# A change to a kernel

A Trainium2 kernel in raw Bass. Each change is traced through the code before it is run; then its result is given, and at the end why.

## The inputs

From the reference program:

~~~python
kernel_name = 'mk_xattn_ffn_d1_seqx_r8_46d9ff'
~~~

The reference program's inputs, by name, type and shape:

~~~text
x: float32 [64, 64, 128]
ctx_2048: float32 [64, 64, 256]
mask_BxS2_fk1: float32 [64, 64]
L0_xattn_W_src: float32 [256, 256]
L0_xattn_b_src: float32 [256]
L0_xattn_W_tgt: float32 [128, 128]
L0_xattn_b_tgt: float32 [128]
L0_xattn_W_out: float32 [128, 256]
L0_xattn_b_out: float32 [128]
L0_ffn_w_gate: float32 [352, 128]
L0_ffn_w_up: float32 [352, 128]
L0_ffn_w_down: float32 [128, 352]
~~~

## The kernel

This version passes the check below. Parts that the changes do not touch are left out, as marked.

~~~python
from contextlib import ExitStack
import concourse.bass as bass
from concourse import mybir
F32 = mybir.dt.float32
BF16 = mybir.dt.bfloat16
ALU = mybir.AluOpType
ACT = mybir.ActivationFunctionType
AX = mybir.AxisListType
P = 128
B, S, D = 64, 64, 128
C = 256
I = 352
H, HD = 8, 16
BLK = 16
TILES = 4
GT = TILES * P
NG = B * S // GT
PAIRS = H // 2
IP = 384
# ... lines 20 to 32 stand in the diff
    for k in range(2):
        step(k // 2, k % 2)
    with eng.Fori(1, NG // 2) as h:
        for par in range(2):
            step(h, par)
    for k in range(NG, NG + 2):
        step(k // 2, k % 2)
def run_lagged(eng, step, after_first=None):
    step(0, 0)
    if after_first:
        after_first()
    for k in range(1, 3):
        step(k // 2, k % 2)
    with eng.Fori(1, NG // 2 - 1) as h:
        step(h, 1)
        step(h + 1, 0)
    for k in range(NG - 1, NG + 3):
# ... lines 50 to 56 stand in the diff
        def bank(name):
            return ctx.enter_context(nc.psum_tensor(name, [P, 512], F32))
        def sem(name):
            return ctx.enter_context(nc.semaphore(name))
        def sems(name, n=2):
            return [sem(f"{name}{i}") for i in range(n)]
        ident = sb("ident", [P, P])
        sel = sb("sel", [2, 2, S], BF16)
        minus_half = sb("minus_half", [P, TILES])
# ... lines 66 to 75 stand in the diff
        xq_all = sb("xq_all", [P, NG * TILES, D])
        cT = [sb(f"cT{s}", [P, 2, GT]) for s in range(2)]
        mask_bc = [sb(f"mask_bc{s}", [P, GT]) for s in range(2)]
        mask_b = [sb(f"mask_b{s}", [2, TILES, S]) for s in range(2)]
        neg_mask = [sb(f"neg_mask{s}", [2, TILES, S], BF16) for s in range(2)]
        st1, mv1 = sb("st1", [P, TILES, 6]), sb("mv1", [P, TILES, 2])
        ve1, rs1 = sb("ve1", [P, TILES]), sb("rs1", [P, TILES])
        xn = sb("xn", [P, TILES, D])
        xnT = [sb(f"xnT{s}", [P, GT]) for s in range(2)]
        q_m = [sb(f"q_m{s}", [P, GT]) for s in range(2)]
        kf = [sb(f"kf{s}", [P, GT]) for s in range(2)]
        k_bd = [sb(f"k_bd{s}", [P, H, GT]) for s in range(2)]
        val = [sb(f"val{s}", [P, TILES, 2, PAIRS, 2 * HD]) for s in range(2)]
        mx = [sb(f"mx{i}", [P, H]) for i in range(2)]
        neg_mx = [sb(f"neg_mx{i}", [P, H]) for i in range(2)]
        prob = [sb(f"prob{j}", [P, H * S]) for j in range(TILES)]
        den = [sb(f"den{i}", [P, H]) for i in range(2)]
        rden = [sb(f"rden{i}", [P, H]) for i in range(2)]
        probT = [sb(f"probT{i}", [P, PAIRS, P]) for i in range(2)]
        updT = sb("updT", [P, GT])
# ... lines 96 to 108 stand in the diff
        ah = [sb(f"ah{i}", [P, I]) for i in range(2)]
        uh = [sb(f"uh{i}", [P, I]) for i in range(2)]
        rh = [sb(f"rh{i}", [P, I]) for i in range(2)]
# ... lines 112 to 119 stand in the diff
        g_bank, u_bank, ht_bank, t_bank, d_bank = banks[0:2], banks[2:4], banks[4:6], banks[6], banks[7]
        held = {n: sem(f"held_{n}") for n in ("sp", "pool", "dve")}
# ... lines 122 to 128 stand in the diff
            sem(n) for n in ("stat1", "aggr1", "var1", "rstd1", "xn_ok", "xb_ok", "nm_ok"))
# ... lines 130 to 141 stand in the diff
        out_tiles = out.rearrange("(n p) d -> p n d", p=P)
        cT_halves = ctxT.rearrange("(c p) t -> p c t", p=P)
        mask_tiles = mask.rearrange("(n b) s -> b n s", b=2)
        def tiles(g, n=TILES, j=0):
# ... lines 146 to 148 left out
        def _(sp):
            def load(h, par):
                g, s = h * 2 + par, par
                if past(g - 1):
                    sp.wait_ge(xn_ok, g - 1)
                    sp.sem_inc(held["sp"], 1)
                sp.dma_start(x_all[:, tiles(g), :], x_tiles[:, tiles(g), :]).then_inc(ld_x[s], 16)
                if past(g - 1):
                    sp.wait_ge(pe_v, g - 1)
                    sp.sem_inc(held["sp"], 1)
                if past(g - 1):
                    sp.wait_ge(pe_k, g - 1)
                    sp.sem_inc(held["sp"], 1)
                sp.dma_start(cT[s][:, :, :], cT_halves[:, :, bass.ds(g * GT, GT)]).then_inc(ld_c[s], 16)
                if past(g - 1):
                    sp.wait_ge(qm_ok, g - 1)
                    sp.sem_inc(held["sp"], 1)
                if past(g - 1):
                    sp.wait_ge(nm_ok, g - 1)
                    sp.sem_inc(held["sp"], 1)
                sp.dma_start(mask_bc[s][:, :],
                             mask_rows[:, bass.ds(g * GT, GT)].to_broadcast([P, GT])).then_inc(ld_m[s], 16)
                sp.dma_start(mask_b[s][:, :, :], mask_tiles[:, tiles(g), :]).then_inc(ld_m[s], 16)
            def spread_k(h, par):
                g, s = h * 2 + par, par
                sp.wait_ge(kf_ok, g + 1)
                sp.sem_inc(held["sp"], 1)
# ... lines 176 to 181 stand in the diff
                sp.dma_start(dst, src).then_inc(s, 16)
# ... lines 183 to 200 stand in the diff
                    if not isinstance(g1, int) or g1 + 1 < NG:
                        load_next(h, par)
                    spread_k(h, par)
            def load_next(h, par):
                load(h + par, 1 - par)
            for k in range(2):
                attn_step(0, k)
            with sp.Fori(1, NG // 2 - 1) as h:
                for par in range(2):
                    attn_step(h, par)
            for k in range(NG - 2, NG):
                attn_step(k // 2, k % 2)
            def xq_load(h, par):
                g, s = h * 2 + par, par
                sp.wait_ge(xq_ok, g + 2)
                sp.sem_inc(held["sp"], 1)
                if past(g - 1):
                    sp.wait_ge(pe_T, g - 1)
                    sp.sem_inc(held["sp"], 1)
                sp.dma_start(xqs[s][:, :, :], xq_all[:, tiles(g), :]).then_inc(ld_q[s], 16)
            def store(h, par):
                g, s = h * 2 + par, par
                sp.wait_ge(yo_ok, g + 1)
                sp.sem_inc(held["sp"], 1)
                sp.dma_start(out_tiles[:, tiles(g), :], y_out[s][:, :, :]).then_inc(out_d[s], 16)
            for k in range(4):
                xq_load(k // 2, k % 2)
            with sp.Fori(2, NG // 2) as h:
# ... lines 229 to 231 left out
            for k in range(NG - 4, NG):
                store(k // 2, k % 2)
            for s in range(2):
                sp.wait_ge(out_d[s], 16 * (NG // 2) + 16)
        @block.gpsimd
        def _(pool):
            pool.sem_inc(y2_ok, 1)
            pool.sem_inc(xq_ok, 1)
            nc.gpsimd.memset(ident[:, :], 0.0).then_inc(c_zero, 1)
            nc.gpsimd.memset(sel[:, :, :], 0.0).then_inc(c_zero, 1)
            nc.gpsimd.memset(minus_half[:, :], -0.5).then_inc(c_zero, 1)
            pool.wait_ge(c_zero, 3)
            nc.gpsimd.affine_select(out=ident[:, :], in_=ident[:, :], compare_op=ALU.not_equal, fill=1.0,
# ... lines 245 to 259 stand in the diff
            def mask_rows_of(h, par):
                g, s = h * 2 + par, par
                pool.wait_ge(ld_m[s], (h + 1) * 32)
                if past((g - 1) * TILES):
                    pool.wait_ge(pe_sb, (g - 1) * TILES)
                pool.sem_inc(held["pool"], 1)
                nc.gpsimd.tensor_scalar(neg_mask[s][:, :, :], mask_b[s][:, :, :], BIG, -BIG,
                                        ALU.mult, ALU.add).then_inc(nm_ok, 1)
            def y_of(g):
                pool.wait_ge(iv2_ok, g + 1)
                if past(g):
                    pool.wait_ge(r2_ok, g + 1)
                nc.gpsimd.tensor_tensor(y2[:, :, :], xn2[:, :, :],
                                        iv2[:, :].unsqueeze(2).to_broadcast([P, TILES * NB_X, BLK]),
                                        ALU.mult).then_inc(y2_ok, 1)
            def xq_of(g):
                pool.wait_ge(r2_ok, g + 2)
                nc.gpsimd.tensor_tensor(xq_all[:, tiles(g), :].rearrange("p t (n k) -> p (t n) k", k=BLK),
                                        r2[:, :, :],
                                        sc2[:, :].unsqueeze(2).to_broadcast([P, TILES * NB_X, BLK]),
                                        ALU.mult).then_inc(xq_ok, 1)
            def normalise_probs(n, j):
                pool.wait_ge(rd_ok, n + 1)
                p3 = prob[j][:, :].rearrange("p (h s) -> p h s", h=H)
                nc.gpsimd.tensor_tensor(p3, p3, rden[j % 2][:, :].unsqueeze(2).to_broadcast([P, H, S]),
                                        ALU.mult).then_inc(pn_ok, 1)
            def attn_step(h, par):
                g1 = h * 2 + par
                g2, g4 = g1 - 1, g1 - 3
                for j in range(TILES):
                    if lagged(g2, g2 * TILES + j - 1):
                        normalise_probs(g2 * TILES + j - 1, (j - 1) % TILES)
                    if j == 0 and on(g4):
                        rstd(var2, ve2, rstd2, rs2, g4)
                    if j == 1 and on(g1 + 1):
                        rstd(var1, ve1, rstd1, rs1, g1 + 1)
                    if j == 1 and on(g1):
                        mask_rows_of(h, par)
                    if j == 2 and on(g4):
                        y_of(g4)
                    if j == 3 and on(g1 + 1):
# ... lines 301 to 309 stand in the diff
                    pool.wait_ge(rh_ok, n - 1)
                nc.gpsimd.tensor_tensor(yh[i][:, :].rearrange("p (n k) -> p n k", k=BLK),
                                        hh[i][:, :].rearrange("p (n k) -> p n k", k=BLK),
                                        ivh[i][:, :].unsqueeze(2).to_broadcast([P, NB_H, BLK]),
                                        ALU.mult).then_inc(yh_ok, 1)
            def hq_tile(n, j):
# ... lines 316 to 319 left out
                nc.gpsimd.tensor_tensor(hq[i][:, 0:I].rearrange("p (n k) -> p n k", k=BLK),
                                        rh[i][:, :].rearrange("p (n k) -> p n k", k=BLK),
                                        sch[j][:, :].unsqueeze(2).to_broadcast([P, NB_H, BLK]),
                                        ALU.mult).then_inc(hq_ok, 1)
# ... lines 324 to 333 left out
        def _(act):
            def xnT_evac(g, s):
                act.wait_ge(pe_xnT, g + 1)
                if past(g - 1):
# ... lines 338 to 347 stand in the diff
                    act.wait_ge(pe_av, (g - 1) * TILES)
                act.wait_ge(v_zero, 2)
                vp = w0[:, :].rearrange("r (t p e d) -> r t p e d", t=TILES, p=PAIRS, e=2)
                for b in range(2):
                    for e in range(2):
                        last = nc.scalar.copy(val[s][64 * e:64 * e + 64, :, b, :, HD * e:HD * (e + 1)],
                                              vp[64 * b:64 * b + 64, :, :, e, :])
                last.then_inc(v_sb, 1)
            def exp(n, j):
# ... lines 357 to 362 left out
                for hd in range(H):
                    last = nc.scalar.activation(prob[j][:, hd * S:(hd + 1) * S], sb_bank[i][:, hd * S:(hd + 1) * S],
                                                ACT.Exp, bias=neg_mx[i][:, hd:hd + 1], scale=float(HD) ** -0.5,
                                                accum_out=den[i][:, hd:hd + 1])
                last.then_inc(p_ok, 1)
            def updT_evac(g, s):
# ... lines 369 to 375 stand in the diff
                    act.wait_ge(pe_av, n - 1)
                nc.scalar.copy(probT[i][:, :, :].rearrange("p a t -> p (a t)"), pt_bank[i][:, :]).then_inc(pT_sb, 1)
            def y2_abs(g):
                act.wait_ge(y2_ok, g + 2)
# ... lines 380 to 386 stand in the diff
                for j in range(TILES):
                    if lagged(g2, g2 * TILES + j - 2):
                        probT_evac(g2 * TILES + j - 2, j % 2)
                    if on(g1) and j == 0:
                        xnT_evac(g1, par)
# ... lines 392 to 394 left out
                        exp(g2 * TILES + j, j)
                    if on(g1) and j == 0:
                        k_evac(g1, h, par)
                    if on(g1) and j == 2:
# ... lines 399 to 409 stand in the diff
                    act.wait_ge(pe_gu, (g - 1) * TILES)
                nc.scalar.copy(xqT[s][:, :], t_bank[:, :]).then_inc(xqT_sb, 1)
            def silu(n, i):
                act.wait_ge(pe_gu, n + 1)
                if past(n - 1):
                    act.wait_ge(h_ok, n - 1)
                nc.scalar.activation(sg[i][:, :], g_bank[i][:, 0:I], ACT.Silu).then_inc(sg_ok, 1)
            def h_abs(n, i):
                act.wait_ge(yh_ok, n + 1)
                if past(n - 1):
                    act.wait_ge(rh_ok, n - 1)
                nc.scalar.activation(ah[i][:, :], yh[i][:, :], ACT.Abs, scale=MAGIC).then_inc(ah_ok, 1)
            def hT_evac(n, i):
# ... lines 423 to 425 left out
                nc.scalar.copy(hT[i][:, :, :].rearrange("p c t -> p (c t)"), ht_bank[i][:, 0:IP]).then_inc(hT_sb, 1)
# ... lines 427 to 441 left out
            with act.Fori(1, NG // 2 - 1) as h:
                for par in range(2):
                    ffn_step(h, par)
            for k in range(NG - 2, NG + 1):
                ffn_step(k // 2, k % 2)
        @block.vector
# ... lines 448 to 455 stand in the diff
                    last = nc.vector.bn_stats(st[:, j, :], x_all[:, tiles(g, 1, j), :].rearrange("p a d -> p (a d)"))
                last.then_inc(ok, 1)
            def aggregate(g, st, mv, ve, st_ok, ag_ok, ok):
                dve.wait_ge(st_ok, g + 1)
                dve.sem_inc(held["dve"], 1)
                for j in range(TILES):
                    last = nc.vector.bn_aggr(mv[:, j, :], st[:, j, :])
                last.then_inc(ag_ok, 1)
                dve.wait_ge(ag_ok, g + 1)
                nc.vector.tensor_scalar(ve[:, :], mv[:, :, 1], EPS, None, ALU.add).then_inc(ok, 1)
            def normalise(g, mv, rs, rs_ok, dst, ok):
                dve.wait_ge(rs_ok, g + 1)
                for j in range(TILES):
                    last = nc.vector.tensor_scalar(dst(j), x_all[:, tiles(g, 1, j), :].rearrange("p a d -> p (a d)"),
                                                   mv[:, j, 0:1], rs[:, j:j + 1], ALU.subtract, ALU.mult)
                last.then_inc(ok, 1)
# ... lines 472 to 478 left out
                    dve.wait_ge(pe_xnT, g)
                normalise(g, mv1, rs1, rstd1, lambda j: xn[:, j, :], xn_ok)
            def q_masked(g, h, s):
                dve.wait_ge(pe_q, g + 1)
# ... lines 483 to 489 stand in the diff
                dve.wait_ge(xb_ok, g + 1)
                xs = x_all[:, tiles(g), :]
                nc.vector.tensor_tensor(xs, w0[:, :].rearrange("p (t d) -> p t d", t=TILES), xs, ALU.add).then_inc(x1_ok, 1)
            def x2_add(g):
                dve.wait_ge(pe_ou, g + 2)
                dve.wait_ge(x1_ok, g + 1)
                xs = x_all[:, tiles(g), :]
                nc.vector.tensor_tensor(xs, w1[:, :].rearrange("p (t d) -> p t d", t=TILES), xs, ALU.add).then_inc(x2_ok, 1)
            def row_max(n, i):
                dve.wait_ge(pe_sb, n + 1)
                nc.vector.tensor_reduce(mx[i][:, :], sb_bank[i][:, :].rearrange("p (h s) -> p h s", h=H),
                                        AX.X, ALU.max).then_inc(mx_ok, 1)
# ... lines 502 to 504 left out
                nc.vector.tensor_scalar(neg_mx[i][:, :], mx[i][:, :], -float(HD) ** -0.5, None, ALU.mult).then_inc(nmx_ok, 1)
            def row_sum(n, i):
# ... lines 507 to 509 left out
                nc.vector.reciprocal(rden[i][:, :], den[i][:, :]).then_inc(rd_ok, 1)
            def s3_scale(g):
                if past(g):
                    dve.wait_ge(y2_ok, g + 1)
                normalise(g, mv2, rs2, rstd2,
                          lambda j: xn2[:, j * NB_X:(j + 1) * NB_X, :].rearrange("p n k -> p (n k)"), xn2_ok)
                dve.wait_ge(xn2_ok, g + 1)
                nc.vector.tensor_reduce(am2[:, :], xn2[:, :, :], AX.X, ALU.max,
                                        apply_absolute_value=True).then_inc(am2_ok, 1)
# ... lines 519 to 529 stand in the diff
                    dve.wait_ge(r2_ok, g + 1)
                nc.vector.scalar_tensor_tensor(out=u2[:, :, :], in0=a2[:, :, :], scalar=FLOOR * MAGIC, in1=y2[:, :, :],
                                               op0=ALU.max, op1=ALU.add).then_inc(u2_ok, 1)
                dve.wait_ge(u2_ok, g + 1)
                if past(g):
# ... lines 535 to 565 stand in the diff
                for j in range(TILES):
                    n = g2 * TILES + j
                    if on(g2):
                        row_max(n, j % 2)
                    if lagged(g2, n - 1):
                        row_sum(n - 1, (j - 1) % 2)
                    if j == 0 and on(g1 + 1):
                        s0_stats(h + par, 1 - par)
                    if j == 1 and on(g1):
                        q_masked(g1, h, par)
                    if j == 1 and on(g4):
                        s3_scale(g4)
                    if j == 2 and on(g1 + 1):
                        s0_apply(g1 + 1)
                    if j == 3 and on(g4):
                        s3_round(g4)
                    if j == 3 and on(g1):
                        x1_add(g1)
                    if j == 3 and on(g3):
                        x2_add(g3)
                        s3_stats(g3)
            def s3_stats(g):
# ... lines 588 to 595 stand in the diff
                    dve.wait_ge(yh_ok, n - 1)
                nc.vector.tensor_tensor(hh[i][:, :], u_bank[i][:, 0:I], sg[i][:, :], ALU.mult).then_inc(h_ok, 1)
            def h_max(n, i):
                dve.wait_ge(h_ok, n + 1)
                nc.vector.tensor_reduce(amh[:, :], hh[i][:, :].rearrange("p (n k) -> p n k", k=BLK), AX.X, ALU.max,
                                        apply_absolute_value=True).then_inc(amh_ok, 1)
            def h_scales(n, j):
                i = j % 2
# ... lines 604 to 615 stand in the diff
                    dve.wait_ge(rh_ok, n - 1)
                nc.vector.scalar_tensor_tensor(out=uh[i][:, :], in0=ah[i][:, :], scalar=FLOOR * MAGIC, in1=yh[i][:, :],
                                               op0=ALU.max, op1=ALU.add).then_inc(uh_ok, 1)
            def h_round_down(n, i):
# ... lines 620 to 622 left out
                nc.vector.scalar_tensor_tensor(out=rh[i][:, :], in0=ah[i][:, :], scalar=FLOOR * MAGIC, in1=uh[i][:, :],
                                               op0=ALU.max, op1=ALU.subtract).then_inc(rh_ok, 1)
            def residual(h, par):
                g, s = h * 2 + par, par
                dve.wait_ge(pe_dn, (g + 1) * TILES)
                if not isinstance(h, int) or h > 0:
                    dve.wait_ge(out_d[s], h * 16 + 16)
                nc.vector.tensor_tensor(y_out[s][:, :, :], d_bank[:, :].rearrange("p (t d) -> p t d", t=TILES),
                                        x_all[:, tiles(g), :], ALU.add).then_inc(yo_ok, 1)
# ... lines 632 to 649 left out
        def _(pe):
            def xn_transpose(g):
                pe.wait_ge(xn_ok, g + 1)
                if past(g):
                    pe.wait_ge(x1_ok, g)
                for j in range(TILES):
# ... lines 656 to 661 stand in the diff
                for c in range(2):
                    last = nc.tensor.matmul(w1[:, :], wsT[:, c, 0:D], cT[s][:, c, :], start=(c == 0), stop=(c == 1))
                last.then_inc(pe_k, 1)
            def q_project(g, s):
                pe.wait_ge(xnT_sb, g + 1)
                nc.tensor.matmul(w0[:, :], wtT[:, :], xnT[s][:, :], start=True, stop=True).then_inc(pe_q, 1)
            def v_project(g, s):
                pe.wait_ge(qm_ok, g + 1)
                for j in range(TILES):
                    for c in range(2):
                        last = nc.tensor.matmul(w0[:, j * P:(j + 1) * P], cT[s][:, c, j * P:(j + 1) * P],
                                                wsT[:, c, D:2 * D], start=(c == 0), stop=(c == 1))
                last.then_inc(pe_v, 1)
            def out_x(g, s):
                pe.wait_ge(v_sb, g + 1)
                for j in range(TILES):
                    last = nc.tensor.matmul(w0[:, j * P:(j + 1) * P], xnT[s][:, j * P:(j + 1) * P], woT[:, 0, :],
                                            start=True, stop=True)
                last.then_inc(pe_ox, 1)
            def scores(g, h, j, s):
                n, i = g * TILES + j, j % 2
                if j == 0:
                    pe.wait_ge(qm_ok, g + 1)
                    pe.wait_ge(mv_k[s], 16 * H * h)
# ... lines 686 to 688 left out
                nc.tensor.matmul(sb_bank[i][:, :], sel[:, :, :].rearrange("r b s -> r (b s)"),
                                 neg_mask[s][:, j:j + 1, :].to_broadcast([2, H, S]), start=True, stop=False,
                                 skip_group_check=True)
                for b in range(2):
                    t = slice(j * P + b * S, j * P + (b + 1) * S)
                    last = nc.tensor.matmul(sb_bank[i][64 * b:64 * b + 64, :], q_m[s][:, t], k_bd[s][:, :, t],
                                            start=False, stop=True, skip_group_check=True)
                last.then_inc(pe_sb, 1)
            def prob_transpose(n, j):
# ... lines 698 to 701 left out
                for p in range(PAIRS):
                    last = nc.tensor.transpose(pt_bank[i][:, p * P:(p + 1) * P], prob[j][:, p * P:(p + 1) * P], ident[:, :])
                last.then_inc(pe_pt, 1)
            def attend(n, g, j, s):
                pe.wait_ge(pT_sb, n + 1)
                pe.wait_ge(v_sb, g + 1)
                if j == 0 and past(g - 1):
                    pe.wait_ge(updT_sb, g - 1)
                for b in range(2):
                    for p in range(PAIRS):
                        last = nc.tensor.matmul(av_bank[s][32 * p:32 * p + 32, j * P + b * S:j * P + (b + 1) * S],
# ... lines 713 to 718 stand in the diff
                    pe.wait_ge(kf_ok, g + 3)
                if past(g):
                    pe.wait_ge(x2_ok, g + 1)
                for j in range(TILES):
                    last = nc.tensor.matmul(w1[:, j * P:(j + 1) * P], updT[:, j * P:(j + 1) * P], woT[:, 1, :],
                                            start=True, stop=True)
# ... lines 725 to 731 stand in the diff
                h2 = h + par
                for j in range(TILES):
                    n = g2 * TILES + j
                    gl, jl, sl = (g2, j - 2, 1 - par) if j >= 2 else (g3, j + 2, par)
# ... lines 736 to 739 left out
                    if on(g1):
                        if j == 0:
                            xn_transpose(g1)
                            k_project(g1, h, par)
                        if j == 1:
                            q_project(g1, par)
                        if j == 2:
                            v_project(g1, par)
                    if on(g1) and j == 3:
# ... lines 749 to 770 stand in the diff
                    pe.wait_ge(xqT_sb, g)
                for j in range(TILES):
                    last = nc.tensor.transpose(t_bank[:, j * P:(j + 1) * P], xqs[s][:, j, :], ident[:, :])
                last.then_inc(pe_T, 1)
            def gate_up(g, j, s):
                n, i = g * TILES + j, j % 2
                if j == 0:
                    pe.wait_ge(xqT_sb, g + 1)
                if past(n - 1):
                    pe.wait_ge(h_ok, n - 1)
                for c, b in enumerate((g_bank[i], u_bank[i])):
                    last = nc.tensor.matmul(b[:, 0:I], xqT[s][:, j * P:(j + 1) * P], guT[:, c, :],
                                            start=True, stop=True)
                last.then_inc(pe_gu, 1)
            def h_transpose(n, i):
# ... lines 786 to 788 left out
                for c in range(3):
                    last = nc.tensor.transpose(ht_bank[i][:, c * P:(c + 1) * P], hq[i][:, c * P:(c + 1) * P], ident[:, :])
                last.then_inc(pe_hT, 1)
            def down(n, g, j):
# ... lines 793 to 796 left out
                for c in range(3):
                    last = nc.tensor.matmul(d_bank[:, j * P:(j + 1) * P], hT[j % 2][:, c, :], wdT[:, c, :],
                                            start=(c == 0), stop=(c == 2))
                last.then_inc(pe_dn, 1)
            xq_transpose(0, 0, 0)
            pe.wait_ge(w_sb, 3)
# ... lines 803 to 816 left out
            with pe.Fori(1, NG // 2 - 1) as h:
                for par in range(2):
                    ffn_step(h, par)
            for k in range(NG - 2, NG + 1):
                ffn_step(k // 2, k % 2)
def lagged(g, n):
    return not isinstance(g, int) or 0 <= n < NG * TILES
def kernel(x, ctx_2048, mask_BxS2_fk1, L0_xattn_W_src, L0_xattn_b_src, L0_xattn_W_tgt, L0_xattn_b_tgt,
           L0_xattn_W_out, L0_xattn_b_out, L0_ffn_w_gate, L0_ffn_w_up, L0_ffn_w_down):
    import numpy as np
# ... lines 827 to 833 stand in the diff
        "ctxT": lay(np.asarray(ctx_2048).reshape(B * S, C).T),
# ... lines 835 to 843 stand in the diff
        "wu": lay(np.asarray(L0_ffn_w_up)),
        "wd": lay(np.asarray(L0_ffn_w_down)),
    }
    nc = bacc.Bacc("TRN2", target_bir_lowering=False, num_devices=1)
    args = [nc.dram_tensor(f"in_{n}", a.shape, mybir.dt.from_np(a.dtype), kind="ExternalInput").ap()
            for n, a in arrays.items()]
    out = nc.dram_tensor("out_y", (B * S, D), F32, kind="ExternalOutput").ap()
    xattn_ffn(nc, *args, out)
    r = run_bass_kernel_spmd(nc, [{f"in_{n}": a for n, a in arrays.items()}], core_ids=[0])
    return r.results[0]["out_y"].reshape(B, S, D)
~~~

## The check

Each version is built for the chip and then run in the instruction-level simulator with its race detector on. The run must end, and the outputs must be finite and agree with the reference within bounds. A version can fail by a data race, a semaphore race, a deadlock, NaN or inf, wrong values, a read of memory that it has not written, or a refusal by the build. The simulator fills memory that was never written with NaN and refuses most reads of bytes that still belong to an earlier tile. The race detector takes semaphore waits and drains, with what follows from them, as order. Queue order serves between TensorE's matmuls and transposes, except in the row-tile case below; on another engine it does not order a compute instruction's write after an earlier compute instruction's read, whatever the distance. It also counts as data races, when nothing orders them, two engines on one PSUM bank and 32-partition quadrant, reads included; two matmuls from different row tiles of one tiling mode into one bank and quadrant; and two Pool instructions in which different Q7 cores both read or both write the same 16 partitions, the cores being counted from each operand's start partition. A wait on an engine's compute instruction covers its earlier compute instructions. Most reads of SBUF or PSUM bytes last written under another tensor's name are refused, padding included.

## Change 1, to the kernel above

~~~diff
--- before.py
+++ after.py
@@ -20,13 +20,14 @@
 NB_X, NB_H = D // BLK, I // BLK
 WP = 88
 WR = I // WP
+WBLK = 2 * WR * NB_X
+WALL = WBLK + IP // BLK
 EPS = 1e-5
-U32 = mybir.dt.uint32
-NO_SIGN = 0x7FFFFFFF
 BIG = 1e30
 FLOOR = 1.0 + 2.0 ** -20
 MAGIC = 2.0 ** 22
-DOWN = 1.0 - 2.0 ** -22
+SIXTH_UP = (1.0 + 2.0 ** -22) / 6.0
+TINY, TINY_UP = 1e-12, 1e-12 * (1.0 + 2.0 ** -22)
 def past(value):
     return not isinstance(value, int) or value > 0
 def run_steps(eng, step):
@@ -50,7 +51,7 @@
         step(k // 2, k % 2)
 def on(g):
     return not isinstance(g, int) or 0 <= g < NG
-def xattn_ffn(nc, x, ctxT, mask, mask_rows, WsT, bs, WtT, bt, WoT, bo, wg, wu, wd, out):
+def xattn_ffn(nc, x, ctxT, mask, mask_rows, WsT, bkvq, WtT, WoT, bo, wg, wu, wd, out):
     with ExitStack() as ctx:
         def sb(name, shape, dt=F32):
             return ctx.enter_context(nc.sbuf_tensor(name, shape, dt))
@@ -66,10 +67,10 @@
         wsT = sb("wsT", [P, 2, 2 * D])
         wtT = sb("wtT", [P, D])
         woT = sb("woT", [P, 2, D])
-        b_k, b_v, b_q = sb("b_k", [P, 1]), sb("b_v", [P, 1]), sb("b_q", [P, 1])
+        b_kvq = sb("b_kvq", [P, 3])
+        b_k, b_v, b_q = (b_kvq[:, i:i + 1] for i in range(3))
         b_out = sb("b_out", [P, 1, D])
-        w_rows = sb("w_rows", [WP, 2 * WR, D])
-        wd_rows = sb("wd_rows", [P, IP])
+        w_all = sb("w_all", [P, WALL, BLK])
         guT = sb("guT", [P, 2, I])
         wdT = sb("wdT", [P, 3, D])
         x_all = sb("x_all", [P, NG * TILES, D])
@@ -96,13 +97,13 @@
         st2, mv2 = sb("st2", [P, TILES, 6]), sb("mv2", [P, TILES, 2])
         ve2, rs2 = sb("ve2", [P, TILES]), sb("rs2", [P, TILES])
         xn2 = sb("xn2", [P, TILES * NB_X, BLK])
-        am2, sc2, rc2, iv2 = (sb(n, [P, TILES * NB_X]) for n in ("am2", "sc2", "rc2", "iv2"))
+        am2, sc2, up2, iv2 = (sb(n, [P, TILES * NB_X]) for n in ("am2", "sc2", "up2", "iv2"))
         y2, a2, u2, r2 = (sb(n, [P, TILES * NB_X, BLK]) for n in ("y2", "a2", "u2", "r2"))
         xqs = [sb(f"xqs{s}", [P, TILES, D]) for s in range(2)]
         xqT = [sb(f"xqT{s}", [P, GT]) for s in range(2)]
         sg = [sb(f"sg{i}", [P, I]) for i in range(2)]
         hh = [sb(f"hh{i}", [P, I]) for i in range(2)]
-        amh, rch = sb("amh", [P, NB_H]), sb("rch", [P, NB_H])
+        amh, uph = sb("amh", [P, NB_H]), sb("uph", [P, NB_H])
         sch = [sb(f"sch{j}", [P, NB_H]) for j in range(TILES)]
         ivh = [sb(f"ivh{i}", [P, NB_H]) for i in range(2)]
         yh = [sb(f"yh{i}", [P, I]) for i in range(2)]
@@ -112,8 +113,9 @@
         hq = [sb(f"hq{i}", [P, IP]) for i in range(2)]
         hT = [sb(f"hT{i}", [P, 3, P]) for i in range(2)]
         y_out = [sb(f"y_out{s}", [P, TILES, D]) for s in range(2)]
-        wq_a, wq_y, wq_m = (sb(n, [P, 2 * WR * D]) for n in ("wq_a", "wq_y", "wq_m"))
-        wq_sc, wq_rc = sb("wq_sc", [P, 2 * WR * NB_X]), sb("wq_rc", [P, 2 * WR * NB_X])
+        wq_am, wq_nsc, wq_up, wq_iv = (sb(n, [P, WALL]) for n in ("wq_am", "wq_nsc", "wq_up", "wq_iv"))
+        wq_y, wq_a, wq_u, wq_r = (sb(n, [P, WALL, BLK]) for n in ("wq_y", "wq_a", "wq_u", "wq_r"))
+        warm = sb("warm", [P, TILES])
         banks = [bank(f"bank{i}") for i in range(8)]
         sb_bank, pt_bank, av_bank = banks[0:2], banks[2:4], banks[4:6]
         w0, w1 = banks[6], banks[7]
@@ -122,7 +124,9 @@
         ld_w, ld_fw, ld_x, ld_c, ld_m = sem("ld_w"), sem("ld_fw"), sems("ld_x"), sems("ld_c"), sems("ld_m")
         mv_k, ld_q, out_d = sems("mv_k"), sems("ld_q"), sems("out_d")
         c_zero, c_id, k_zero, v_zero = (sem(n) for n in ("c_zero", "c_id", "k_zero", "v_zero"))
-        fw_zero, w_step, w_t, w_sb = (sem(n) for n in ("fw_zero", "w_step", "w_t", "w_sb"))
+        fw_zero, w_zero, w_t, w_sb = (sem(n) for n in ("fw_zero", "w_zero", "w_t", "w_sb"))
+        wam_ok, wup_ok, wiv_ok, wy_ok, wa_ok, wu_ok, wr_ok, wq_ok = (
+            sem(n) for n in ("wam_ok", "wup_ok", "wiv_ok", "wy_ok", "wa_ok", "wu_ok", "wr_ok", "wq_ok"))
         pe_xnT, pe_k, pe_q, pe_v, pe_ox = (sem(n) for n in ("pe_xnT", "pe_k", "pe_q", "pe_v", "pe_ox"))
         pe_sb, pe_pt, pe_av, pe_ou = (sem(n) for n in ("pe_sb", "pe_pt", "pe_av", "pe_ou"))
         stat1, aggr1, var1, rstd1, xn_ok, xb_ok, nm_ok = (
@@ -130,12 +134,12 @@
         xnT_sb, kf_ok, qm_ok, v_sb, x1_ok = (sem(n) for n in ("xnT_sb", "kf_ok", "qm_ok", "v_sb", "x1_ok"))
         mx_ok, nmx_ok, p_ok, rd_ok, pn_ok, pT_sb, updT_sb, x2_ok = (
             sem(n) for n in ("mx_ok", "nmx_ok", "p_ok", "rd_ok", "pn_ok", "pT_sb", "updT_sb", "x2_ok"))
-        stat2, aggr2, var2, rstd2, xn2_ok, am2_ok, sc2_ok, rc2_ok, iv2_ok, y2_ok, a2_ok, u2_ok, r2_ok, xq_ok = (
-            sem(n) for n in ("stat2", "aggr2", "var2", "rstd2", "xn2_ok", "am2_ok", "sc2_ok", "rc2_ok",
+        stat2, aggr2, var2, rstd2, xn2_ok, am2_ok, sc2_ok, up2_ok, iv2_ok, y2_ok, a2_ok, u2_ok, r2_ok, xq_ok = (
+            sem(n) for n in ("stat2", "aggr2", "var2", "rstd2", "xn2_ok", "am2_ok", "sc2_ok", "up2_ok",
                              "iv2_ok", "y2_ok", "a2_ok", "u2_ok", "r2_ok", "xq_ok"))
         pe_T, pe_gu, pe_hT, pe_dn = (sem(n) for n in ("pe_T", "pe_gu", "pe_hT", "pe_dn"))
-        xqT_sb, sg_ok, h_ok, amh_ok, sch_ok, rch_ok, ivh_ok, yh_ok = (
-            sem(n) for n in ("xqT_sb", "sg_ok", "h_ok", "amh_ok", "sch_ok", "rch_ok", "ivh_ok", "yh_ok"))
+        xqT_sb, sg_ok, h_ok, amh_ok, sch_ok, uph_ok, ivh_ok, yh_ok = (
+            sem(n) for n in ("xqT_sb", "sg_ok", "h_ok", "amh_ok", "sch_ok", "uph_ok", "ivh_ok", "yh_ok"))
         ah_ok, uh_ok, rh_ok, hq_ok, hT_sb, yo_ok = (
             sem(n) for n in ("ah_ok", "uh_ok", "rh_ok", "hq_ok", "hT_sb", "yo_ok"))
         x_tiles = x.rearrange("(n p) d -> p n d", p=P)
@@ -176,6 +180,8 @@
                 if past((g - 1) * TILES):
                     sp.wait_ge(pe_sb, (g - 1) * TILES)
                     sp.sem_inc(held["sp"], 1)
+                if isinstance(g, int) and g < 2:
+                    sp.wait_ge(k_zero, 3)
                 for i in range(H):
                     sp.dma_start(k_bd[s][HD * i:HD * (i + 1), i, :], kf[s][HD * i:HD * (i + 1), :]).then_inc(mv_k[s], 16)
             def ld(dst, src, s):
@@ -183,18 +189,8 @@
             for s in range(2):
                 sp.sem_inc(out_d[s], 16)
             load(0, 0)
-            ld(wsT[:, :, :], WsT.rearrange("(c p) o -> p c o", p=P), ld_w)
-            ld(wtT[:, :], WtT, ld_w)
-            ld(b_k[:, :], bs[0:D, :], ld_w)
-            ld(b_v[:, :], bs[D:2 * D, :], ld_w)
-            ld(b_q[:, :], bt, ld_w)
             ld(woT[:, :, :], WoT.rearrange("(c p) o -> p c o", p=P), ld_w)
             ld(b_out[:, 0, :], bo.to_broadcast([P, D]), ld_w)
-            ld(w_rows[:, 0:WR, :], wg.rearrange("(r p) k -> p r k", p=WP), ld_fw)
-            ld(w_rows[:, WR:2 * WR, :], wu.rearrange("(r p) k -> p r k", p=WP), ld_fw)
-            ld(wd_rows[:, 0:I], wd, ld_fw)
-            sp.wait_ge(k_zero, 2)
-            sp.sem_inc(held["sp"], 1)
             def attn_step(h, par):
                 g1 = h * 2 + par
                 if on(g1):
@@ -245,15 +241,11 @@
                                     base=0, pattern=[[-1, P]], channel_multiplier=1).then_inc(c_id, 1)
             nc.gpsimd.affine_select(out=sel[:, :, :], in_=sel[:, :, :], compare_op=ALU.not_equal, fill=1.0,
                                     base=0, pattern=[[-1, 2], [0, S]], channel_multiplier=1).then_inc(c_id, 1)
-            for s in range(2):
-                nc.gpsimd.memset(val[s][:, :, :, :, :], 0.0).then_inc(v_zero, 1)
-            for i in range(2):
-                nc.gpsimd.memset(hq[i][:, I:IP], 0.0).then_inc(fw_zero, 1)
             def rstd(var_sem, var, ok, res, g):
                 pool.wait_ge(var_sem, g + 1)
                 nc.gpsimd.tensor_tensor(res[:, :], var[:, :], minus_half[:, :], ALU.pow).then_inc(ok, 1)
             def add_bias(g):
-                pool.wait_ge(ld_w, 16 * 7)
+                pool.wait_ge(ld_w, 16 * 5)
                 pool.wait_ge(xn_ok, g + 1)
                 xs = x_all[:, tiles(g), :]
                 nc.gpsimd.tensor_tensor(xs, xs, b_out[:, :, :].to_broadcast([P, TILES, D]), ALU.add).then_inc(xb_ok, 1)
@@ -301,9 +293,24 @@
                         add_bias(g1 + 1)
                     if j == 3 and on(g4):
                         xq_of(g4)
+            def weights_y():
+                pool.wait_ge(wiv_ok, 1)
+                nc.gpsimd.tensor_tensor(wq_y[:, :, :], w_all[:, :, :],
+                                        wq_iv[:, :].unsqueeze(2).to_broadcast([P, WALL, BLK]), ALU.mult).then_inc(wy_ok, 1)
+            def weights_scaled():
+                pool.wait_ge(wr_ok, 1)
+                nc.gpsimd.tensor_tensor(w_all[:, :, :], wq_r[:, :, :],
+                                        wq_nsc[:, :].unsqueeze(2).to_broadcast([P, WALL, BLK]), ALU.mult).then_inc(wq_ok, 1)
             rstd(var1, ve1, rstd1, rs1, 0)
+            nc.gpsimd.memset(k_bd[0][:, H // 2:H, :], 0.0).then_inc(k_zero, 1)
+            for s in range(2):
+                nc.gpsimd.memset(val[s][:, :, :, :, :], 0.0).then_inc(v_zero, 1)
+            weights_y()
             add_bias(0)
-            run_lagged(pool, attn_step)
+            nc.gpsimd.memset(k_bd[1][:, :, :], 0.0).then_inc(k_zero, 1)
+            for i in range(2):
+                nc.gpsimd.memset(hq[i][:, I:IP], 0.0).then_inc(fw_zero, 1)
+            run_lagged(pool, attn_step, weights_scaled)
             def y_tile(n, i):
                 pool.wait_ge(ivh_ok, n + 1)
                 if past(n - 1):
@@ -338,10 +345,11 @@
                     act.wait_ge(pe_ox, g - 1)
                 nc.scalar.copy(xnT[s][:, :], w0[:, :]).then_inc(xnT_sb, 1)
             def k_evac(g, h, s):
+                act.wait_ge(ld_w, 16 * 5)
                 act.wait_ge(pe_k, g + 1)
                 if past(h):
                     act.wait_ge(mv_k[s], 16 * H * h)
-                nc.scalar.activation(kf[s][:, :], w1[:, :], ACT.Identity, bias=b_k[:, 0:1]).then_inc(kf_ok, 1)
+                nc.scalar.activation(kf[s][:, :], w1[:, :], ACT.Identity, bias=b_k).then_inc(kf_ok, 1)
             def v_evac(g, s):
                 act.wait_ge(pe_v, g + 1)
                 if past((g - 1) * TILES):
@@ -369,7 +377,7 @@
                 act.wait_ge(pe_av, (g + 1) * TILES)
                 if past(g):
                     act.wait_ge(pe_ou, g + 1)
-                nc.scalar.activation(updT[:, :], av_bank[s][:, :], ACT.Identity, bias=b_v[:, 0:1]).then_inc(updT_sb, 1)
+                nc.scalar.activation(updT[:, :], av_bank[s][:, :], ACT.Identity, bias=b_v).then_inc(updT_sb, 1)
             def probT_evac(n, i):
                 act.wait_ge(pe_pt, n + 1)
                 if past(n - 1):
@@ -380,7 +388,25 @@
                 if past(g):
                     act.wait_ge(r2_ok, g + 1)
                 nc.scalar.activation(a2[:, :, :], y2[:, :, :], ACT.Abs, scale=MAGIC).then_inc(a2_ok, 1)
-            act.wait_ge(ld_w, 16 * 7)
+            def weights_abs():
+                act.wait_ge(wy_ok, 1)
+                nc.scalar.activation(wq_a[:, :, :], wq_y[:, :, :], ACT.Abs, scale=MAGIC).then_inc(wa_ok, 1)
+            def weight_evac(c):
+                act.wait_ge(w_t, c + 1)
+                if c < 2:
+                    nc.scalar.copy(guT[:, c, :], w0[:, 0:I]).then_inc(w_sb, 1)
+                else:
+                    nc.scalar.copy(wdT[:, :, :].rearrange("p c n -> p (c n)"), w0[:, 0:IP]).then_inc(w_sb, 1)
+            act.dma_start(wsT[:, :, :], WsT.rearrange("(c p) o -> p c o", p=P)).then_inc(ld_w, 16)
+            act.dma_start(b_kvq[:, :], bkvq).then_inc(ld_w, 16)
+            act.dma_start(wtT[:, :], WtT).then_inc(ld_w, 16)
+            act.wait_ge(w_zero, 2)
+            for r, w in ((0, wg), (1, wu)):
+                act.dma_start(w_all[0:WP, r * WBLK // 2:(r + 1) * WBLK // 2, :].rearrange("p (r n) k -> p r (n k)", r=WR),
+                              w.rearrange("(r p) k -> p r k", p=WP)).then_inc(ld_fw, 16)
+            act.dma_start(w_all[:, WBLK:WBLK + NB_H, :].rearrange("p n k -> p (n k)"), wd).then_inc(ld_fw, 16)
+            act.wait_ge(c_zero, 3)
+            nc.scalar.activation(warm[:, :], minus_half[:, :], ACT.Exp)
             def attn_step(h, par):
                 g1 = h * 2 + par
                 g2, g3, g4 = g1 - 1, g1 - 2, g1 - 3
@@ -399,11 +425,9 @@
                         v_evac(g1, par)
                     if on(g4) and j == 2:
                         y2_abs(g4)
-            run_lagged(act, attn_step)
-            act.wait_ge(w_t, 3)
-            nc.scalar.copy(guT[:, 0, :], g_bank[0][:, 0:I]).then_inc(w_sb, 1)
-            nc.scalar.copy(guT[:, 1, :], u_bank[0][:, 0:I]).then_inc(w_sb, 1)
-            nc.scalar.copy(wdT[:, :, :].rearrange("p c n -> p (c n)"), ht_bank[0][:, 0:IP]).then_inc(w_sb, 1)
+                    if isinstance(g1, int) and g1 == NG and j < 3:
+                        weight_evac(j)
+            run_lagged(act, attn_step, weights_abs)
             def xqT_evac(g, s):
                 act.wait_ge(pe_T, g + 1)
                 if past((g - 1) * TILES):
@@ -448,8 +472,9 @@
         def _(dve):
             dve.sem_inc(x2_ok, 1)
             dve.sem_inc(r2_ok, 1)
-            for s in range(2):
-                nc.vector.memset(k_bd[s][:, :, :], 0.0).then_inc(k_zero, 1)
+            nc.vector.memset(w_all[64:P, 0:WBLK, :], 0.0).then_inc(w_zero, 1)
+            nc.vector.memset(w_all[:, WBLK + NB_H:WALL, :], 0.0).then_inc(w_zero, 1)
+            nc.vector.memset(k_bd[0][:, 0:H // 2, :], 0.0).then_inc(k_zero, 1)
             def stats(g, st, ok):
                 dve.sem_inc(held["dve"], 1)
                 for j in range(TILES):
@@ -483,7 +508,7 @@
                 dve.wait_ge(ld_m[s], (h + 1) * 32)
                 if past((g - 1) * TILES):
                     dve.wait_ge(pe_sb, (g - 1) * TILES)
-                nc.vector.scalar_tensor_tensor(out=q_m[s][:, :], in0=w0[:, :], scalar=b_q[:, 0:1],
+                nc.vector.scalar_tensor_tensor(out=q_m[s][:, :], in0=w0[:, :], scalar=b_q,
                                                in1=mask_bc[s][:, :], op0=ALU.add, op1=ALU.mult).then_inc(qm_ok, 1)
             def x1_add(g):
                 dve.wait_ge(pe_ox, g + 1)
@@ -519,11 +544,10 @@
                 dve.wait_ge(am2_ok, g + 1)
                 if past(g):
                     dve.wait_ge(xq_ok, g + 1)
-                nc.vector.tensor_scalar(sc2[:, :], am2[:, :], -1.0 / 6.0, -1e-12, ALU.mult, ALU.min).then_inc(sc2_ok, 1)
-                dve.wait_ge(sc2_ok, g + 1)
-                nc.vector.reciprocal(rc2[:, :], sc2[:, :]).then_inc(rc2_ok, 1)
-                dve.wait_ge(rc2_ok, g + 1)
-                nc.vector.tensor_scalar(iv2[:, :], rc2[:, :], -DOWN, None, ALU.mult).then_inc(iv2_ok, 1)
+                nc.vector.tensor_scalar(up2[:, :], am2[:, :], SIXTH_UP, TINY_UP, ALU.mult, ALU.max).then_inc(up2_ok, 1)
+                nc.vector.tensor_scalar(sc2[:, :], am2[:, :], -1.0 / 6.0, -TINY, ALU.mult, ALU.min).then_inc(sc2_ok, 1)
+                dve.wait_ge(up2_ok, g + 1)
+                nc.vector.reciprocal(iv2[:, :], up2[:, :]).then_inc(iv2_ok, 1)
             def s3_round(g):
                 dve.wait_ge(a2_ok, g + 1)
                 if past(g):
@@ -535,31 +559,26 @@
                     dve.wait_ge(xq_ok, g + 1)
                 nc.vector.scalar_tensor_tensor(out=r2[:, :, :], in0=a2[:, :, :], scalar=FLOOR * MAGIC, in1=u2[:, :, :],
                                                op0=ALU.max, op1=ALU.subtract).then_inc(r2_ok, 1)
-            steps = [0]
-            def link(ins):
-                steps[0] += 1
-                ins.then_inc(w_step, 1)
-                dve.wait_ge(w_step, steps[0])
-            def quantise(w, rows, nb):
-                a, y, m = (t[0:rows, 0:nb * BLK].rearrange("p (n k) -> p n k", k=BLK) for t in (wq_a, wq_y, wq_m))
-                sc, rc = wq_sc[0:rows, 0:nb], wq_rc[0:rows, 0:nb]
-                per_block = lambda t: t.unsqueeze(2).to_broadcast([rows, nb, BLK])
-                link(nc.vector.tensor_reduce(sc, w, AX.X, ALU.max, apply_absolute_value=True))
-                link(nc.vector.tensor_scalar(sc, sc, 1.0 / 6.0, 1e-12, ALU.mult, ALU.max))
-                link(nc.vector.reciprocal(rc, sc))
-                link(nc.vector.tensor_scalar(rc, rc, DOWN, None, ALU.mult))
-                link(nc.vector.tensor_tensor(y, w, per_block(rc), ALU.mult))
-                link(nc.vector.tensor_scalar(m.bitcast(U32), y.bitcast(U32), NO_SIGN, None, ALU.bitwise_and))
-                link(nc.vector.tensor_scalar(m, m, FLOOR, MAGIC, ALU.max, ALU.mult))
-                link(nc.vector.tensor_tensor(a, y, m, ALU.add))
-                link(nc.vector.tensor_tensor(a, a, m, ALU.subtract))
-                link(nc.vector.tensor_tensor(w, a, per_block(sc), ALU.mult))
-            def quantise_weights():
+            def weights_scales():
                 dve.wait_ge(ld_fw, 16 * 3)
-                quantise(w_rows[:, :, :].rearrange("p r (n k) -> p (r n) k", k=BLK), WP, 2 * WR * NB_X)
-                quantise(wd_rows[:, 0:I].rearrange("p (n k) -> p n k", k=BLK), P, NB_H)
+                dve.wait_ge(w_zero, 2)
+                nc.vector.tensor_reduce(wq_am[:, :], w_all[:, :, :], AX.X, ALU.max,
+                                        apply_absolute_value=True).then_inc(wam_ok, 1)
+                dve.wait_ge(wam_ok, 1)
+                nc.vector.tensor_scalar(wq_up[:, :], wq_am[:, :], SIXTH_UP, TINY_UP, ALU.mult, ALU.max).then_inc(wup_ok, 1)
+                nc.vector.tensor_scalar(wq_nsc[:, :], wq_am[:, :], -1.0 / 6.0, -TINY, ALU.mult, ALU.min)
+                dve.wait_ge(wup_ok, 1)
+                nc.vector.reciprocal(wq_iv[:, :], wq_up[:, :]).then_inc(wiv_ok, 1)
+            def weights_round():
+                dve.wait_ge(wa_ok, 1)
+                nc.vector.scalar_tensor_tensor(out=wq_u[:, :, :], in0=wq_a[:, :, :], scalar=FLOOR * MAGIC,
+                                               in1=wq_y[:, :, :], op0=ALU.max, op1=ALU.add).then_inc(wu_ok, 1)
+                dve.wait_ge(wu_ok, 1)
+                nc.vector.scalar_tensor_tensor(out=wq_r[:, :, :], in0=wq_a[:, :, :], scalar=FLOOR * MAGIC,
+                                               in1=wq_u[:, :, :], op0=ALU.max, op1=ALU.subtract).then_inc(wr_ok, 1)
             s0_stats(0, 0)
             s0_apply(0)
+            weights_scales()
             def attn_step(h, par):
                 g1 = h * 2 + par
                 g2, g3, g4 = g1 - 1, g1 - 2, g1 - 3
@@ -588,8 +607,7 @@
                 dve.wait_ge(x2_ok, g + 2)
                 stats(g, st2, stat2)
                 aggregate(g, st2, mv2, ve2, stat2, aggr2, var2)
-            nc.vector.memset(wd_rows[:, I:IP], 0.0).then_inc(fw_zero, 1)
-            run_lagged(dve, attn_step, quantise_weights)
+            run_lagged(dve, attn_step, weights_round)
             def h_product(n, i):
                 dve.wait_ge(sg_ok, n + 1)
                 if past(n - 1):
@@ -604,12 +622,11 @@
                 dve.wait_ge(amh_ok, n + 1)
                 if past(n - 3):
                     dve.wait_ge(hq_ok, n - 3)
-                nc.vector.tensor_scalar(sch[j][:, :], amh[:, :], -1.0 / 6.0, -1e-12,
+                nc.vector.tensor_scalar(uph[:, :], amh[:, :], SIXTH_UP, TINY_UP, ALU.mult, ALU.max).then_inc(uph_ok, 1)
+                nc.vector.tensor_scalar(sch[j][:, :], amh[:, :], -1.0 / 6.0, -TINY,
                                         ALU.mult, ALU.min).then_inc(sch_ok, 1)
-                dve.wait_ge(sch_ok, n + 1)
-                nc.vector.reciprocal(rch[:, :], sch[j][:, :]).then_inc(rch_ok, 1)
-                dve.wait_ge(rch_ok, n + 1)
-                nc.vector.tensor_scalar(ivh[i][:, :], rch[:, :], -DOWN, None, ALU.mult).then_inc(ivh_ok, 1)
+                dve.wait_ge(uph_ok, n + 1)
+                nc.vector.reciprocal(ivh[i][:, :], uph[:, :]).then_inc(ivh_ok, 1)
             def h_round_up(n, i):
                 dve.wait_ge(ah_ok, n + 1)
                 if past(n - 1):
@@ -656,6 +673,7 @@
                     last = nc.tensor.transpose(w0[:, j * P:(j + 1) * P], xn[:, j, :], ident[:, :])
                 last.then_inc(pe_xnT, 1)
             def k_project(g, h, s):
+                pe.wait_ge(ld_w, 16 * 5)
                 pe.wait_ge(ld_c[s], (h + 1) * 16)
                 if past(g - 2):
                     pe.wait_ge(x2_ok, g - 2 + 1)
@@ -713,6 +731,23 @@
                                                 val[s][:, j, b, p, :], probT[j % 2][:, p, b * S:(b + 1) * S],
                                                 start=True, stop=True)
                 last.then_inc(pe_av, 1)
+            def weight_transpose(c):
+                if c == 0:
+                    pe.wait_ge(wq_ok, 1)
+                    pe.wait_ge(x1_ok, NG)
+                else:
+                    pe.wait_ge(w_sb, c)
+                if c < 2:
+                    for r in range(WR):
+                        b = (c * WR + r) * NB_X
+                        last = nc.tensor.transpose(w0[:, r * WP:(r + 1) * WP], w_all[0:WP, b:b + NB_X, :].rearrange(
+                            "p n k -> p (n k)"), ident[0:WP, 0:WP])
+                else:
+                    for r in range(IP // P):
+                        b = WBLK + r * NB_X
+                        last = nc.tensor.transpose(w0[:, r * P:(r + 1) * P], w_all[:, b:b + NB_X, :].rearrange(
+                            "p n k -> p (n k)"), ident[:, :])
+                last.then_inc(w_t, 1)
             def out_upd(g):
                 pe.wait_ge(updT_sb, g + 1)
                 if on(g + 2):
@@ -725,7 +760,6 @@
                 last.then_inc(pe_ou, 1)
             pe.sem_inc(pe_ou, 1)
             pe.wait_ge(c_id, 2)
-            pe.wait_ge(ld_w, 16 * 7)
             def attn_step(h, par):
                 g1 = h * 2 + par
                 g2, g3 = g1 - 1, g1 - 2
@@ -749,22 +783,16 @@
                         out_x(g1, par)
                     if on(g3) and j == 3:
                         out_upd(g3)
+                    if isinstance(g1, int) and g1 == NG and j < 3:
+                        weight_transpose(j)
                     if lagged(g2, n - 2):
                         attend(n - 2, gl, jl, sl)
             run_steps(pe, attn_step)
-            pe.wait_ge(w_step, 20)
-            pe.wait_ge(fw_zero, 3)
+            pe.wait_ge(fw_zero, 2)
             pe.wait_ge(p_ok, NG * TILES)
             pe.wait_ge(pT_sb, NG * TILES)
             pe.wait_ge(updT_sb, NG)
             pe.wait_ge(x2_ok, NG + 1)
-            for gate, b in ((0, g_bank[0]), (1, u_bank[0])):
-                for r in range(WR):
-                    last = nc.tensor.transpose(b[:, r * WP:(r + 1) * WP], w_rows[:, gate * WR + r, :], ident[0:WP, 0:WP])
-                last.then_inc(w_t, 1)
-            for c in range(3):
-                last = nc.tensor.transpose(ht_bank[0][:, c * P:(c + 1) * P], wd_rows[:, c * P:(c + 1) * P], ident[:, :])
-            last.then_inc(w_t, 1)
             def xq_transpose(g, h, s):
                 pe.wait_ge(ld_q[s], (h + 1) * 16)
                 if past(g):
@@ -827,7 +855,7 @@
     import concourse.bacc as bacc
     from concourse.bass_utils import run_bass_kernel_spmd
     lay = np.ascontiguousarray
-    ws, b_src = np.asarray(L0_xattn_W_src).T, np.asarray(L0_xattn_b_src)
+    ws = np.asarray(L0_xattn_W_src).T
     mask = np.asarray(mask_BxS2_fk1)
     arrays = {
         "x": lay(np.asarray(x).reshape(B * S, D)),
@@ -835,9 +863,8 @@
         "mask": lay(mask),
         "mask_rows": lay(mask.reshape(1, B * S)),
         "WsT": lay(ws),
-        "bs": lay(b_src.reshape(2 * D, 1)),
+        "bkvq": lay(np.concatenate([np.asarray(L0_xattn_b_src), np.asarray(L0_xattn_b_tgt)]).reshape(3, D).T),
         "WtT": lay(np.asarray(L0_xattn_W_tgt).T),
-        "bt": lay(np.asarray(L0_xattn_b_tgt).reshape(D, 1)),
         "WoT": lay(np.asarray(L0_xattn_W_out).T),
         "bo": lay(np.asarray(L0_xattn_b_out).reshape(1, D)),
         "wg": lay(np.asarray(L0_ffn_w_gate)),
~~~

### Trace

Step 1, hunks in order.
- Constants: WBLK = 2·4·8 = 64, WALL = 64 + 24 = 88; SIXTH_UP, TINY and TINY_UP replace DOWN and NO_SIGN.
- Signature: `bkvq` replaces bs and bt.
- Buffers: b_kvq, w_all [128, 88, 16], the wq_* set, up2, uph and warm.
- Semaphores: w_zero and the w*_ok chain replace w_step; up2_ok and uph_ok replace rc*.
- SP: k_zero 3 inside spread_k; weight loads removed.
- Pool: memsets moved, k_bd parts added, ld_w 80, weights_y and weights_scaled.
- ACT: three ld_w and three ld_fw loads, warm, weights_abs, weight_evac at g1 == NG.
- DVE: w_all and k_bd[0] memsets, scale formulas, weights_scales and weights_round, h_scales.
- PE: ld_w moved into k_project, weight_transpose on w0, FFN preamble waits. Host: packed bias.

Step 2, arguments. The dict order x, ctxT, mask, mask_rows, WsT, bkvq, WtT, WoT, bo, wg, wu, wd matches the signature. Concatenating 256 + 128 values, `reshape(3, D).T`, puts k, v, q in columns 0, 1, 2, as b_k, b_v, b_q take them.

Step 3, space. Removed: 4096 + 1536 + 12288 + 512 bytes, about 18.4 KB. Added: 5632 + 1408 + 22528 + 16 = 29584. The large tensors (x_all and xq_all 32768, k_bd 32768, the rest) with these come to about 204300 bytes against about 208 KiB, so more than 8 KB remains.

Step 4, ld_w. Increments: SP woT and b_out, ACT wsT, b_kvq and wtT: 5·16 = 80, the full total, so no partial count can satisfy the wait. Is each reader behind it? PE reads wsT in k_project after `pe.wait_ge(ld_w, 16 * 5)`; wtT and woT come later on PE. ACT waits in k_evac, before b_v in updT_evac. DVE reads b_q after pe_q, which follows PE's wait. Pool waits in add_bias.

Step 5, w_all's first writes. DVE zeroes partitions 64..127 of blocks 0..63 and blocks 86..87 everywhere, w_zero 2. The ACT loads write partitions 0..87, overlapping 64..87, but stand behind `act.wait_ge(w_zero, 2)`. The wd load covers blocks 64..85 on 128 partitions. Every byte is written before the tensor_reduce, which waits ld_fw 48 and w_zero 2. The "(n k)" merge is 8·16 = 128 contiguous elements.

Step 6, weight chain. am, up, nsc, then `dve.wait_ge(wup_ok, 1)` and the reciprocal. wq_nsc has no increment; its reader on Pool waits wr_ok, from a later DVE instruction, which covers it. y on Pool (wiv_ok), abs on ACT (wy_ok), u and r on DVE (wa_ok, wu_ok), w_all rewritten on Pool (wr_ok). Pool's own earlier read of w_all is ordered by wy_ok → wa_ok → wr_ok. Pool operands all start at partition 0.

Step 7, values. r = max(a, FM) − (max(a, FM) + y) = −round(y), times a negative scale, gives the positive product. For a zero block am = 0, up = TINY_UP, y = 0 and r = 0: finite. The inverse is 1/(am·(1+2^-22)/6); the roundings of constant, product, reciprocal and y add to at most about 2.25e-7 against the nudge of 2.38e-7, so it still leans down as DOWN did.

Step 8, start-up deadlock? SP at g = 0 issues load(0,1) with no waits, then waits kf_ok 1 and k_zero 3. The third increment is Pool's k_bd[1] memset, after weights_y (wiv_ok) and add_bias(0) (ld_w, xn_ok 1). wiv_ok needs ACT's loads, which need only DVE's first two memsets. xn_ok needs rstd1, which Pool issues first. None needs SP past its wait. After step 0, ACT waits wy_ok, already reachable; DVE waits wa_ok, and ACT's step 0 needs DVE's q_masked(0), earlier in DVE's step 0. Pool waits wr_ok last. The chain has no cycle.

Step 9, k_bd. DVE clears heads 0..3 of slot 0, Pool heads 4..7 and all of slot 1; the bytes are disjoint, three increments, and only 3 is awaited. The SP copies follow, and scores follow mv_k. Later groups sit behind the same SP queue wait. The `held` increment is absent here; other multi-instruction waits such as `normalise` have none either, and the Trainium skill states no such need.

Step 10, w0 at g1 = 8. PE step 8 and ACT step 8 are both Python ints. j = 0: `pe.wait_ge(x1_ok, NG)` requires x1_add(7), the last reader of w0; xn_transpose(7) waits x1_ok 7 at the same position one step earlier, so the wait has the steady shape. j = 1: PE waits w_sb 1, from ACT's j = 0 after exp(28), which needs scores 28, issued at PE j = 0. Could a hidden updT_evac(6) stand in ACT's j = 0? It needs pe_av 28, thus attend(27), which needs probT_evac(27) from ACT's j = 1; the kernel that passes would then lock, so it is not there. j = 2: PE waits w_sb 2, from ACT's j = 1; exp(29) needs scores 29, and a possible updT_evac there needs attend(27) at PE j = 1. Both are earlier on PE. The position of scores within the j body is in left-out lines, but they stand before the `if on(g1)` block.

Step 11, w0 is t_bank. `xq_transpose(0, 0, 0)` writes bank 6 before `pe.wait_ge(w_sb, 3)`. Is weight_evac(2) finished reading? PE has waited `pT_sb, NG * TILES`; probT_evac(31) is issued in ACT step 9, after weight_evac(2) in step 8 at j = 2, and the wait covers it. The bank is free. The w_sb 3 wait precedes the first use of guT.

Step 12, shapes. b = (c·4 + r)·8, reaching 56 + 8 = 64; output columns r·88 up to 352, inside a bank. For wd, b = 64, 72, 80 up to 88, columns to 384, with the padding zero. Both evacuations read only columns just written. Operands are fp32.

Step 13, up2, sc2 and am2. Is am2's rewrite ordered after the un-awaited sc2 read? s3_scale(g+1) waits y2_ok g+2, so y_of(g) is done, which waited iv2_ok g+1; that reciprocal covers sc2. up2's rewrite waits xq_ok g+1, behind Pool's y_of(g−1), which waited iv2_ok g. Pool's read of sc2 is behind r2_ok.

Step 14, FFN scales. uph(n) follows the wait on amh_ok n+1, from h_max(n), which lies after reciprocal(n−1) because amh has one buffer. For amh, h_max(n+1) waits h_ok n+2; this covers the sch(n) read if h_product(n+1) is issued after h_scales(n). The DVE ffn_step order is left out, so this stays a residual risk. sch[j] on Pool is read behind waits partly left out; ivh's writer is behind yh_ok n−1 through h_product.

Step 15, the rest. warm reads minus_half after c_zero 3 and is never read. fw_zero drops to 2 with its third memset gone; hq is cleared before run_lagged. No waits on w_step, rc2_ok or rch_ok remain in printed lines.

Step 16, weighing. No printed line leads to a fault. The riskiest new access is the reuse of w0 for the weights followed by xq_transpose, closed by `pe.wait_ge(pT_sb, NG * TILES)`. The remaining doubt is the amh rewrite in the unseen DVE order, which would be a data race. The forecast is a pass.

Verdict before the run: it passes the check (chance of passing: 82 in 100).

### Result

The version passed the check.

## Why change 1 passed

A near version failed with a data race:

~~~text
RaceCondition: Serialization hazard (Pool instruction with Q7 core 4 writing SBUF partitions 64-79 then Pool instruction with Q7 core 0 writing SBUF partitions 64-79): the earlier instruction is Pool instruction #9 and engine Pool is only synchronized with Pool instructions through #7 when the current instruction issues; two Q7 cores both reading, or both writing, the same 16 SBUF partitions at the same time can corrupt data and hang the Pool engine (seen on trn2 hardware). Make the Pool engine wait for the earlier instruction's completion before it issues the current one.
Earlier instruction:
[cut]
~~~

From that version to this one:

~~~diff
--- before.py
+++ after.py
@@ -242,8 +242,4 @@
             nc.gpsimd.affine_select(out=sel[:, :, :], in_=sel[:, :, :], compare_op=ALU.not_equal, fill=1.0,
                                     base=0, pattern=[[-1, 2], [0, S]], channel_multiplier=1).then_inc(c_id, 1)
-            nc.gpsimd.memset(w_all[64:P, 0:WBLK, :], 0.0).then_inc(w_zero, 1)
-            pool.wait_ge(w_zero, 1)
-            nc.gpsimd.memset(w_all[:, WBLK + NB_H:WALL, :], 0.0).then_inc(w_zero, 1)
-            pool.wait_ge(w_zero, 2)
             def rstd(var_sem, var, ok, res, g):
                 pool.wait_ge(var_sem, g + 1)
@@ -477,4 +473,6 @@
             dve.sem_inc(x2_ok, 1)
             dve.sem_inc(r2_ok, 1)
+            nc.vector.memset(w_all[64:P, 0:WBLK, :], 0.0).then_inc(w_zero, 1)
+            nc.vector.memset(w_all[:, WBLK + NB_H:WALL, :], 0.0).then_inc(w_zero, 1)
             nc.vector.memset(k_bd[0][:, 0:H // 2, :], 0.0).then_inc(k_zero, 1)
             def stats(g, st, ok):
~~~

The easiest place to break was the zero fill of `w_all[64:P, 0:WBLK, :]`, the one compute operand in the new weight preparation that starts at partition 64. The near version issued it on Pool. The check says that the Q7 cores are counted from each operand's start partition, and the message names the clash: core 0 writes partitions 64-79 there, while in an instruction over 128 partitions from 0 core 4 does. Two cores writing the same 16 partitions need a completion wait or an explicit drain between the two Pool instructions, even when the bytes differ.

The likely earlier instruction is the `affine_select` on `ident`: it increments `c_id`, for which Pool does not wait. `pool.wait_ge(c_zero, 3)` covers only the memsets before it. The message's text for the pair is cut. The waits on `w_zero` came after the partition-64 memset and could not protect it from what preceded it.

This version issues `nc.vector.memset(w_all[64:P, 0:WBLK, :], 0.0)` and the padding memset on the Vector engine, which has no Q7 cores. Every printed Pool operand now starts at partition 0, so core k stays on the same partitions. ACT's loads over rows 64-87 remain behind `act.wait_ge(w_zero, 2)`, and `weights_scales` waits for both `ld_fw` 48 and `w_zero` 2.

On a chip. No chip run of this version is shown, and a pass in the simulator leaves that open.

The trace in hindsight. The forecast was right. Step 6 touches the deciding rule in "Pool operands all start at partition 0", but only for the weight chain. Step 5 places the partition-64 memset on DVE without asking what that choice of engine avoids; steps 9 and 15 leave the moved Pool memsets unexamined for core mapping. The recounts agree: 80 for `ld_w`, 29584 bytes added, and 203948 bytes for the listed tensors unpadded, against "about 204300". Step 10 inferred from left-out lines that no `updT_evac` blocks ACT, and step 14 guessed the order of `h_max` after the reciprocal. The pass shows no deadlock and no reported race there.

To carry over. When a memset or other compute instruction on a slice that starts above partition 0 is placed on Pool, count its Q7 cores from that start and look for a completion wait or an explicit drain after the preceding Pool instructions on the same partitions, whatever bytes they touch.
